# A change to a kernel

A Trainium2 kernel in raw Bass. Each change is traced through the code before it is run; then its result is given, and at the end why.

## The inputs

The reference program's inputs, by name, type and shape:

~~~text
x: float32 [1250, 1024]
src: int32 [21250]
dst: int32 [21250]
edge_weight: float32 [21250]
L0_gnn_bias: float32 [1024]
L1_gnn_rms_w: float32 [1024]
L1_gnn_W_down: float32 [1024, 256]
L1_gnn_Wl: float32 [256, 256]
L1_gnn_Wr: float32 [256, 256]
L1_gnn_att: float32 [4, 64]
L1_gnn_W_up: float32 [256, 1024]
L2_gnn_W: float32 [1024, 1024]
L2_gnn_b: float32 [1024]
L3_gnn_W_self0: float32 [1024, 1024]
L3_gnn_W_neigh0: float32 [1024, 1024]
L3_gnn_b0: float32 [1024]
L3_gnn_W_self1: float32 [1024, 1024]
L3_gnn_W_neigh1: float32 [1024, 1024]
L3_gnn_b1: float32 [1024]
~~~

## The kernel

This version passes the check below. Parts that the changes do not touch are left out, as marked.

~~~python
from contextlib import ExitStack
import concourse.bass as bass
from concourse import mybir
DT = mybir.dt
F32, F32R, BF16, I32 = DT.float32, DT.float32r, DT.bfloat16, DT.int32
ALU = mybir.AluOpType
ACT = mybir.ActivationFunctionType
AX = mybir.AxisListType
P = 128
NODES, EDGES = 1250, 21250
FEAT, HID, HEADS = 1024, 256, 4
HEAD_DIM = HID // HEADS
BLOCKS = -(-NODES // P)
ROWS = BLOCKS * P
KB = FEAT // P
HALF = 512
PAIR = 2 * P
PAIRS = -(-EDGES // PAIR)
SELF = PAIRS
QUADS = -(-PAIRS // 2)
TILES = 2 * (PAIRS + BLOCKS)
BATCH = -(-QUADS // BLOCKS)
BATCHES = -(-QUADS // BATCH)
BATCH_TILES = 4 * BATCH
STORED = BATCH_TILES * (BATCHES + BLOCKS)
PAD_NODE = ROWS - 1
NO_NODE = 4 * ROWS
FAR = 1000.0
EPS = 1e-5
RMS_EPS = 1e-6
SLOPE = 0.2
BOUND = 40.0
MASKED = -1.0e30
class Memory:
    def __init__(self, nc, ctx, stage):
        self.nc, self.ctx, self.stage, self.named = nc, ctx, stage, []
    def sb(self, name, shape, dtype=F32):
        return self.ctx.enter_context(self.nc.sbuf_tensor(f"{self.stage}_{name}", shape, dtype))
    def ps(self, name, shape):
        return self.ctx.enter_context(self.nc.psum_tensor(f"{self.stage}_{name}", shape, F32))
    def sem(self, name):
        self.named.append(self.ctx.enter_context(self.nc.semaphore(f"{self.stage}_{name}")))
# ... lines 43 to 57 stand in the diff
        iota_i = m.sb("iota_i", [P, ROWS], I32)
        node_i = m.sb("node_i", [P, BLOCKS], I32)
        row_i = m.sb("row_i", [P, 1], I32)
        dst_i = m.sb("dst_i", [P, TILES], I32)
        src_i = m.sb("src_i", [P, TILES], I32)
        first = m.sb("first", [P, BLOCKS])
        last = m.sb("last", [P, BLOCKS])
        rank = m.sb("rank", [P, 2])
        groups = [(g["pairs"], io["dst_by_pair"], PAIRS), (g["quads"], io["dst_by_quad"], QUADS)]
        dst_rows = [m.sb(f"dst_rows{n}", [P, d.shape[1]], I32) for n, (_, d, _) in enumerate(groups)]
        reach = [m.sb(f"reach{n}", [P, 2]) for n in range(2)]
        hit = [m.sb(f"hit{n}", [P, 2, BLOCKS]) for n in range(2)]
        found = [m.sb(f"found{n}", [P, P]) for n in range(2)]
        most = [m.sb(f"most{n}", [P, 1]) for n in range(2)]
        limits = [m.sb(f"limits{n}", [1, 2 * BLOCKS]) for n in range(2)]
        stores = m.sb("stores", [1, BLOCKS + 1])
        batches = m.sb("batches", [1, BLOCKS], I32)
        found_t = [m.ps(f"found_t{n}", [P, P]) for n in range(2)]
        most_t = [m.ps(f"most_t{n}", [1, P]) for n in range(2)]
        loaded, made, ident_step = (m.sem(n) for n in "loaded made ident_step".split())
        found_ready, found_turned, most_ready, most_turned = (
            m.sem(n) for n in "found_ready found_turned most_ready most_turned".split())
        block = m.block()
        @block.sync
        def _(sp):
            for (_, dram, _), tile in zip(groups, dst_rows):
                sp.dma_start(tile[:, :], dram).then_inc(loaded, 16)
            sp.dma_start(dst_i[:, :], io["dst_cols"]).then_inc(loaded, 16)
            sp.dma_start(src_i[:, :], io["src_cols"]).then_inc(loaded, 16)
            sp.dma_start(g["weight"][:, :], io["weight_cols"]).then_inc(loaded, 16)
        @block.gpsimd
        def _(pool):
            pool.iota(iota_i[:, :], pattern=[[1, ROWS]], base=0, channel_multiplier=0).then_inc(made, 1)
            pool.iota(node_i[:, :], pattern=[[P, BLOCKS]], base=0, channel_multiplier=1).then_inc(made, 1)
            pool.iota(row_i[:, :], pattern=[[0, 1]], base=0, channel_multiplier=1).then_inc(made, 1)
            pool.memset(g["ident"][:, :], 0.0).then_inc(ident_step, 1)
            pool.wait_ge(ident_step, 1)
            pool.affine_select(out=g["ident"][:, :], in_=g["ident"][:, :], compare_op=ALU.not_equal,
                               fill=1.0, base=0, pattern=[[-1, P]], channel_multiplier=1).then_inc(made, 1)
        @block.vector
        def _(dve):
            nc.vector.memset(g["eps"][:, :], EPS)
            nc.vector.memset(g["rms_eps"][:, :], RMS_EPS)
            nc.vector.memset(g["one"][:, :], 1.0)
            nc.vector.memset(g["src_index"][:, TILES:], 0)
            for n in range(2):
                nc.vector.memset(found[n][:, :], 0.0)
            dve.wait_ge(made, 4)
            nc.vector.tensor_copy(g["iota"][:, :], iota_i[:, :])
            nc.vector.tensor_copy(g["ident_r"][:, :], g["ident"][:, :])
            nc.vector.tensor_copy(g["ident_b"][:, :], g["ident"][:, :])
            nc.vector.tensor_copy(g["node"][:, :], node_i[:, :])
            nc.vector.tensor_scalar(rank[:, 0:1], row_i[:, :], -1.0, FAR, ALU.mult, ALU.add)
            nc.vector.tensor_scalar(rank[:, 1:2], row_i[:, :], 1.0, None, ALU.add)
            nc.vector.tensor_copy(first[:, :], iota_i[:, :].rearrange("p (b n) -> p b n", n=P)[:, :, 0])
            dve.drain()
            nc.vector.tensor_scalar(last[:, :], first[:, :], float(P - 1), None, ALU.add)
            dve.wait_ge(loaded, 16 * 5)
            nc.vector.tensor_copy(g["dst"][:, :], dst_i[:, :])
            nc.vector.tensor_copy(g["src"][:, :], src_i[:, :])
            nc.vector.tensor_copy(g["src_index"][:, 0:TILES], src_i[:, :])
            nc.vector.tensor_copy(g["weight_hi"][:, :], g["weight"][:, :])
            for n in range(2):
                nc.vector.tensor_reduce(reach[n][:, 0:1], dst_rows[n][:, :], AX.X, ALU.min)
                nc.vector.tensor_reduce(reach[n][:, 1:2], dst_rows[n][:, :], AX.X, ALU.max)
            dve.drain()
            nc.vector.tensor_tensor(g["weight_lo"][:, :], g["weight"][:, :],
                                    g["weight_hi"][:, :].bitcast(F32), ALU.subtract)
            for n in range(2):
                nc.vector.tensor_scalar(hit[n][:, 0, :], last[:, :], reach[n][:, 0:1], None, ALU.is_ge)
                nc.vector.tensor_scalar(hit[n][:, 1, :], first[:, :], reach[n][:, 1:2], None, ALU.is_le)
            dve.drain()
            for n in range(2):
                nc.vector.tensor_tensor(hit[n][:, 0, :], hit[n][:, 0, :], hit[n][:, 1, :], ALU.mult)
            dve.drain()
            for n in range(2):
                nc.vector.tensor_scalar(found[n][:, 0:BLOCKS], hit[n][:, 0, :], rank[:, 0:1], None, ALU.mult)
                nc.vector.tensor_scalar(found[n][:, BLOCKS:2 * BLOCKS], hit[n][:, 0, :], rank[:, 1:2], None,
# ... lines 136 to 140 left out
            for n, (table, _, size) in enumerate(groups):
# ... lines 142 to 144 left out
                dve.drain()
                nc.vector.tensor_scalar(limits[n][:, 0:BLOCKS], limits[n][:, 0:BLOCKS], float(size - 1), None,
                                        ALU.min)
                dve.drain()
                nc.vector.scalar_tensor_tensor(out=limits[n][:, BLOCKS:], in0=limits[n][:, 0:BLOCKS],
                                               scalar=1.0, in1=limits[n][:, BLOCKS:], op0=ALU.add, op1=ALU.max)
                dve.drain()
                nc.vector.tensor_copy(table[:, :], limits[n][:, :])
            dve.drain()
            nc.vector.memset(stores[:, 0:1], 0.0)
            nc.vector.memset(limits[1][:, 2 * BLOCKS - 1:], float(BATCH * BATCHES))
            dve.drain()
            nc.vector.tensor_scalar(limits[1][:, BLOCKS:], limits[1][:, BLOCKS:], 1.0 / BATCH,
                                    0.5 - 0.5 / BATCH, ALU.mult, ALU.add)
            dve.drain()
            nc.vector.tensor_copy(batches[:, :], limits[1][:, BLOCKS:])
            dve.drain()
            nc.vector.tensor_copy(limits[1][:, BLOCKS:], batches[:, :])
            dve.drain()
            for j in range(BLOCKS):
# ... lines 165 to 167 left out
                dve.drain()
            nc.vector.tensor_copy(g["stores"][:, :], stores[:, :])
        @block.tensor
# ... lines 171 to 185 left out
def build_graph(nc, g, wt_hi, wt_lo):
    SLOTS = 2
    with ExitStack() as ctx:
        m = Memory(nc, ctx, "build")
        src_hot = m.sb("src_hot", [P, SLOTS, ROWS], F32R)
        dst_hot = m.sb("dst_hot", [P, SLOTS, P], F32R)
        dst_whi = m.sb("dst_whi", [P, SLOTS, P], F32R)
        dst_wlo = m.sb("dst_wlo", [P, SLOTS, P], F32R)
        zero = m.sb("zero", [P, HALF], F32R)
# ... lines 195 to 199 left out
        zeroed = m.sem("zeroed")
# ... lines 201 to 204 left out
        summed = m.sem("summed")
        weight_out = m.sem("weight_out")
        weight_hi_out = m.sem("weight_hi_out")
        counts_out = m.sem("counts_out")
        turned = m.sem("turned")
        turn_out = m.sem("turn_out")
        turn_stored = m.sem("turn_stored")
        rooted = m.sem("rooted")
        WIDTHS = [(0, HALF), (HALF, HALF), (2 * HALF, ROWS - 2 * HALF)]
        block = m.block()
        PARTS = ((0, KB, True), (KB, BLOCKS, False))
        @block.sync
# ... lines 217 to 224 left out
        @block.vector
        def _(dve):
            nc.vector.memset(zero[:, :].bitcast(F32), 0.0).then_inc(zeroed, 1)
# ... lines 228 to 230 left out
            for j0, j1, with_weight in PARTS:
                with dve.Fori(j0, j1) as j:
                    first, end = pair_range(dve, g, j)
                    with dve.Fori(first, end) as i:
                        c = dve.snap(done)
                        for u in range(SLOTS):
# ... lines 237 to 258 left out
            dve.drain()
            nc.vector.reciprocal(g["inverse"][:, :], g["inverse"][:, :])
        @block.scalar
        def _(act):
# ... lines 263 to 266 left out
            for j0, j1, with_weight in PARTS:
                with act.Fori(j0, j1) as j:
                    if with_weight:
                        first, end = pair_range(act, g, j)
                        with act.Fori(first, end) as i:
                            c = act.snap(done)
                            for u in range(SLOTS):
# ... lines 274 to 290 left out
            act.drain()
            nc.scalar.activation(g["root"][:, :], g["degree"][:, :], ACT.Sqrt, bias=g["one"][:, :])\
                .then_inc(rooted, 1)
        @block.tensor
        def _(pe):
            pe.wait_ge(zeroed, 1)
            for u in range(SLOTS):
# ... lines 298 to 300 left out
            for j0, j1, with_weight in PARTS:
                with pe.Fori(j0, j1) as j:
                    first, end = pair_range(pe, g, j)
                    blocks = pe.snap(j + 1)
                    for a, w in WIDTHS:
                        nc.tensor.matmul(count_ps[:, a:a + w], zero[:, 0:P], zero[:, 0:w], start=True,
                                         stop=False, skip_group_check=True)
                    if with_weight:
                        pe.wait_ge(weight_out, blocks)
                        for a in (0, HALF):
                            nc.tensor.matmul(weight_ps[:, a:a + HALF], zero[:, 0:P], zero[:, :], start=True,
                                             stop=False, skip_group_check=True)
                    with pe.Fori(first, end) as i:
                        c = pe.snap(done)
                        for u in range(SLOTS):
# ... lines 316 to 330 left out
                    nc.tensor.matmul(count_ps[:, 0:P], zero[:, 0:P], zero[:, 0:P], start=False, stop=True,
# ... lines 332 to 371 left out
    run("late", BLOCKS - 1, 1, BLOCKS // 2)
def plain(engine, step):
    with engine.Fori(0, BLOCKS // 2) as i:
        n = engine.snap(i + 1)
        step(i * 2, 0, n)
        step(i * 2 + 1, 1, n)
def times16(engine, n):
    return 16 * n if isinstance(n, int) else engine.snap(n * 16)
def plus(engine, n, k):
    return n + k if isinstance(n, int) else engine.snap(n + k)
def rows(dram, tile):
    return dram[bass.ds(tile * P, P), :]
class Moves:
    def __init__(self, m):
        self.m, self.loads, self.store_of = m, [], None
    def free_when(self, tiles, free):
        self.loads = [(d, t, ready, free if t is tiles else f) for d, t, ready, f in self.loads]
    def load(self, name, dram, shape, dtype=F32):
        tiles = self.m.sb(name, [P, 2] + shape, dtype)
        ready, free = self.m.sems(f"{name}_ready"), self.m.sems(f"{name}_free")
        self.loads.append((dram, tiles, ready, free))
        return tiles, ready, free
    def store(self, name, dram):
        tiles = self.m.sb(name, [P, 2, FEAT])
        ready, stored = self.m.sems(f"{name}_ready"), self.m.sems(f"{name}_stored")
        self.store_of = (dram, tiles, ready, stored)
        return tiles, ready, stored
    def program(self, sp, weight):
        dram_out, out, ready_out, stored = self.store_of
        for u in range(2):
            sp.sem_inc(stored[u], 16)
        def load(tile, u, n):
            for dram, tiles, ready, free in self.loads:
                sp.wait_ge(free[u], n)
                dst = tiles[:, u]
                if len(dst.shape) == 3:
                    dst = dst.rearrange("p b n -> p (b n)")
                sp.dma_start(dst.bitcast(F32), rows(dram, tile)).then_inc(ready[u], 16)
        def store(tile, u, n):
            sp.wait_ge(ready_out[u], n)
            sp.dma_start(rows(dram_out, tile), out[:, u, :]).then_inc(stored[u], 16)
        load(0, 0, 1)
        load(1, 1, 1)
        weight.load(sp)
        with sp.Fori(1, BLOCKS // 2) as i:
            n = sp.snap(i + 1)
            before = sp.snap(i)
            for u in range(2):
                load(i * 2 + u, u, n)
                store(i * 2 - 2 + u, u, before)
        for u in range(2):
            store(BLOCKS - 2 + u, u, BLOCKS // 2)
# ... lines 424 to 430 stand in the diff
        self.lo = m.sb(f"{name}_lo", [P, blocks, width], F32R)
        self.raw = m.sb(f"{name}_raw", [P, self.SLOTS, width])
        self.raw_ready = m.sems(f"{name}_raw_ready", self.SLOTS)
        self.raw_free = m.sem(f"{name}_raw_free")
        self.hi_ready = m.sem(f"{name}_hi_ready")
    def load(self, sp):
        for k in range(self.blocks):
            if k >= self.SLOTS:
                sp.wait_ge(self.raw_free, k - self.SLOTS + 1)
            sp.dma_start(self.raw[:, k % self.SLOTS, :], self.dram[k * P:(k + 1) * P, :])\
                .then_inc(self.raw_ready[k % self.SLOTS], 16)
    def high(self, act, nc, blocks=None):
        for k in blocks or range(self.blocks):
            act.wait_ge(self.raw_ready[k % self.SLOTS], 16 * (k // self.SLOTS + 1))
            scale = 1.0 if self.scale is None else self.scale[:, k:k + 1]
            nc.scalar.activation(self.hi[:, k, :], self.raw[:, k % self.SLOTS, :], ACT.Copy, scale=scale)\
                .then_inc(self.hi_ready, 1)
    def low(self, dve, nc):
        for k in range(self.blocks):
            dve.wait_ge(self.hi_ready, k + 1)
            scale = 1.0 if self.scale is None else self.scale[:, k:k + 1]
            nc.vector.scalar_tensor_tensor(out=self.lo[:, k, :], in0=self.raw[:, k % self.SLOTS, :], scalar=scale,
                                           in1=self.hi[:, k, :].bitcast(F32), op0=ALU.mult,
                                           op1=ALU.subtract).then_inc(self.raw_free, 1)
    def wait(self, pe, k):
        pe.wait_ge(self.raw_free, k + 1)
class MadeWeight:
    def __init__(self, hi, lo):
        self.hi, self.lo, self.blocks = hi, lo, KB
    def load(self, sp):
        pass
    def high(self, act, nc):
        pass
    def low(self, dve, nc):
        pass
    def wait(self, pe, k):
        pass
def product(nc, out, hi, lo, split, width=FEAT):
    step = min(width, HALF)
    for k in range(split.blocks):
        split.wait(nc.tensor, k)
        for t, (x, w) in enumerate(((hi, split.hi), (hi, split.lo), (lo, split.hi))):
            for a in range(0, width, step):
                last = nc.tensor.matmul(out[:, a:a + step], x[:, k, :], w[:, k, a:a + step],
                                        start=(k == 0 and t == 0),
                                        stop=(k == split.blocks - 1 and t == 2))
    return last
class Norm:
    def __init__(self, m):
        self.stats = m.sb("ln_stats", [P, 2, 6])
        self.mean_var = m.sb("ln_mean_var", [P, 2])
        self.rstd = m.sb("ln_rstd", [P, 1])
        self.var_ready, self.std_ready = m.sem("ln_var_ready"), m.sem("ln_std_ready")
# ... lines 484 to 487 left out
    def program(self, dve, nc, out, x, n):
        for h in range(2):
            nc.vector.bn_stats(self.stats[:, h, :], x[:, h * HALF:(h + 1) * HALF])
        dve.drain()
# ... lines 492 to 494 left out
        dve.drain()
        return nc.vector.tensor_scalar(out, x, self.mean_var[:, 0:1], self.rstd[:, :], ALU.subtract,
                                       ALU.mult)
def dense_stage(nc, g, name, x_d, y_d, bias_d, weight_d=None, weight_parts=None, parts_out=None):
    with ExitStack() as ctx:
        m = Memory(nc, ctx, name)
# ... lines 501 to 512 left out
        bias_ready = m.sem("bias_ready")
# ... lines 514 to 521 left out
        block = m.block()
        @block.sync
# ... lines 524 to 526 left out
        @block.tensor
# ... lines 528 to 542 left out
        @block.scalar
# ... lines 544 to 558 left out
        @block.vector
        def _(dve):
# ... lines 561 to 574 left out
            def late(tile, u, n):
# ... lines 576 to 580 left out
                if norm:
                    dve.drain()
# ... lines 583 to 585 left out
                    dve.drain()
                    norm.program(dve, nc, y[:, u, :], y[:, u, :], whole).then_inc(y_ready[u], 1)
                else:
                    dve.drain()
                    dve.sem_inc(y_ready[u], 1)
            skewed(dve, early, late, lambda: w.low(dve, nc))
def graph_stage(nc, g, name, parts, y_d, weight_d, scale, kind, added_d=None, bias_d=None, x_d=None):
    with ExitStack() as ctx:
        m = Memory(nc, ctx, name)
# ... lines 595 to 602 left out
        if kind == "gcn":
            bias = m.sb("bias", [P, FEAT])
            bias_ready = m.sem("bias_ready")
# ... lines 606 to 612 left out
        mean_ready = m.sem("mean_ready")
        turned = m.sem("turned")
        hi_ready = m.sem("hi_ready")
        lo_ready = m.sem("lo_ready")
# ... lines 617 to 619 left out
        block = m.block()
        @block.sync
# ... lines 622 to 625 left out
        @block.tensor
# ... lines 627 to 670 left out
        @block.scalar
# ... lines 672 to 710 left out
        @block.vector
        def _(dve):
# ... lines 713 to 721 left out
            def step(tile, u, n):
# ... lines 723 to 731 left out
                if kind == "gcn":
# ... lines 733 to 736 left out
                    dve.drain()
                    nc.vector.scalar_tensor_tensor(out=out, in0=out, scalar=0.0, in1=x[:, u, :], op0=ALU.max,
                                                   op1=ALU.add).then_inc(x_free[u], 1)
                else:
# ... lines 741 to 744 left out
                    dve.drain()
# ... lines 746 to 751 left out
                dve.drain()
                norm.program(dve, nc, out, out, whole).then_inc(y_ready[u], 1)
            plain(dve, step)
def project_stage(nc, g, x_d, rms_d, down_d, left_d, right_d, xl_d, xr, dst_pairs_d, dst_all):
    with ExitStack() as ctx:
        m = Memory(nc, ctx, "project")
        rms_w = m.sb("rms_w", [P, KB])
        w = WeightSplit(m, "down", down_d, HID, scale=rms_w)
        KH = HID // P
# ... lines 761 to 776 left out
        names = "rms_ready turned squared hi_ready lo_ready multiplied down_ready down_turned dt_hi_ready " \
                "dt_lo_ready xl_whole xl_ready xr_ready"
        s = {n: m.sem(n) for n in names.split()}
        x_ready = m.sems("x_ready")
        xl_stored = m.sems("xl_stored")
        dst_ready = m.sem("dst_ready")
        PART = dst_all.shape[1] // (BLOCKS - 2)
        assert PART * (BLOCKS - 2) == dst_all.shape[1]
        block = m.block()
        @block.sync
# ... lines 787 to 809 left out
        @block.tensor
        def _(pe):
# ... lines 812 to 826 left out
            def multiply_down(tile, u, n):
                c = plus(pe, tile, 1)
                pe.wait_ge(s["dt_lo_ready"], c)
                pe.wait_ge(s["xr_ready"], c)
# ... lines 831 to 834 left out
        @block.scalar
        def _(act):
            load_table(nc, g, ACT.Sqrt)
            def split_high():
                act.wait_ge(s["rms_ready"], 16)
                for split in (w, left, right):
                    split.high(act, nc)
            def take_turned(tile, u, n):
# ... lines 843 to 848 left out
                act.drain()
# ... lines 850 to 862 left out
        @block.vector
        def _(dve):
            dve.sem_inc(s["xr_ready"], 1)
            def split_low():
                for split in (w, left, right):
                    split.low(dve, nc)
# ... lines 869 to 873 left out
            def scale_down(tile, u, n):
# ... lines 875 to 877 left out
                dve.drain()
# ... lines 879 to 883 left out
                nc.vector.tensor_tensor(dt_lo[:, :, :].rearrange("p b n -> p (b n)"), dt_ps[:, :],
                                        dt_hi[:, :, :].rearrange("p b n -> p (b n)").bitcast(F32),
                                        ALU.subtract).then_inc(s["dt_lo_ready"], 1)
            def take_xr(tile, u, n):
                dve.wait_ge(s["xl_whole"], plus(dve, tile, 1))
                nc.vector.tensor_copy(xr[:, bass.ds(tile, 1), :].rearrange("p b n -> p (b n)"), xr_ps[:, :])\
                    .then_inc(s["xr_ready"], 1)
            interleaved(dve, [("late", take_down), ("early", take_turned), ("late", take_xr),
                              ("early", scale_down)], split_low)
def attention_stage(nc, g, att_d, dst_all, xl_d, edge_xl_d, xr, mixed_d):
    KH = HID // P
    VISITS = BLOCKS * (QUADS + 1)
    with ExitStack() as ctx:
        m = Memory(nc, ctx, "attention")
        att = m.sb("att", [P, KH])
        ones = m.sb("ones", [P, P])
        att_wide = m.sb("att_wide", [P, HEADS, P], F32R)
        att_cols = m.sb("att_cols", [P, KH, HEADS])
        xr_hi = m.sb("xr_hi", [P, HID], F32R)
        xr_lo = m.sb("xr_lo", [P, HID], F32R)
        node_max = m.sb("node_max", [P, BLOCKS, HEADS])
        tile_max = m.sb("tile_max", [P, HEADS])
        zero = m.sb("zero", [P, HID + HEADS])
        inverse = m.sb("inverse", [P, HEADS])
        mixed = m.sb("mixed", [P, HID])
        index = m.sb("index", [P, BATCH_TILES], I32)
        fetched = m.sb("fetched", [P, BATCH_TILES, HID])
        def slots(name, shape, dtype=F32):
            return [m.sb(f"{name}{s}", shape, dtype) for s in range(2)]
        scores = slots("scores", [P, VISITS * 2, HEADS])
        got = slots("got", [P, 2, HID])
        hot_t = slots("hot_t", [P, PAIR], F32R)
        mask = slots("mask", [P, PAIR], BF16)
        scaled = slots("scaled", [P, KH * PAIR])
        bent = slots("bent", [P, KH * PAIR])
        bent_r = slots("bent_r", [P, KH * PAIR], F32R)
        back = slots("back", [P, 2, HID])
        hot_max = slots("hot_max", [P, PAIR])
        hot = slots("hot", [P, 2, P])
        shifted = slots("shifted", [P, 2, HEADS])
        weighted = slots("weighted", [P, 2, HID + HEADS])
        message_ps = [m.ps(f"message_ps{s}", [P, KH, PAIR]) for s in range(2)]
        spread_ps = [m.ps(f"spread_ps{s}", [P, HEADS, PAIR]) for s in range(2)]
        small_ps = m.ps("small_ps", [P, 2, HEADS])
        mix_ps = m.ps("mix_ps", [P, HID + HEADS])
        score_ps = [small_ps[:, :, :], mix_ps[:, 0:2 * HEADS].rearrange("p (u h) -> p u h", h=HEADS)]
        max_ps = [spread_ps[s][:, 0, 0:2 * HEADS].rearrange("p (u h) -> p u h", h=HEADS) for s in range(2)]
        a = {n: m.sems(f"a_{n}") for n in
             "got_ready hot_ready mask_ready message_ready scaled_ready bent_ready bent_r_ready spread_ready "
             "maxed score_kept".split()}
        b = {n: m.sems(f"b_{n}") for n in
             "back_ready hot_max_ready max_spread shift_ready exp_ready pool_weighted dve_weighted "
# ... lines 936 to 942 stand in the diff
            count = engine.alloc_register(f"quads_{engine.engine.name}_{nc.next_id()}")
            engine.reg_mov(count, 1)
            with engine.Fori(0, BLOCKS) as j:
                first = engine.value_load(g["quads"][0:1, bass.ds(j, 1)], min_val=0, max_val=QUADS - 1)
                end = engine.value_load(g["quads"][0:1, bass.ds(j + BLOCKS, 1)], min_val=1, max_val=QUADS)
                quads = engine.snap(count, min_val=1, max_val=BLOCKS * QUADS + 1)
                if begin:
                    begin(j)
                if early:
                    early(j, 1, engine.snap(j + SELF), engine.snap(quads + j, max_val=VISITS), True,
                          (engine.snap(first * 2, max_val=PAIRS - 2), quads))
                with engine.Fori(first, end) as q:
                    n0 = engine.snap(count, min_val=1, max_val=BLOCKS * QUADS)
                    pending = engine.snap(n0 + j, max_val=VISITS - 1)
                    n1 = engine.snap(n0 + j + 1, max_val=VISITS)
                    pair = engine.snap(q * 2, max_val=PAIRS - 2)
                    other = engine.snap(q * 2 + 1, max_val=PAIRS - 1)
                    if early:
                        early(j, 0, pair, n0, False, (other, n1))
                    if late:
                        late(j, 1, pending)
                    if early:
                        early(j, 1, other, n1, False, (engine.snap(q * 2 + 2, max_val=PAIRS),
                                                       engine.snap(n0 + 1, max_val=BLOCKS * QUADS + 1)))
                    if late:
                        late(j, 0, n0)
                    engine.reg_add(count, count, 1)
                if late:
                    quads = engine.snap(count, min_val=1, max_val=BLOCKS * QUADS + 1)
                    late(j, 1, engine.snap(quads + j, max_val=VISITS))
                if finish:
                    finish(j)
        def stores_of(engine, j):
            return [engine.value_load(g["stores"][0:1, bass.ds(k, 1)] if not isinstance(k, int) else
                                      g["stores"][0:1, k:k + 1], min_val=low, max_val=high)
                    for k, low, high in ((j, 0, BATCHES + BLOCKS), (j + 1, 1, BATCHES + BLOCKS))]
        def hot_by_edge(dve, tiles, free, ready):
            def make(s, pair, j, n):
                dve.wait_ge(free[s], n)
                nc.vector.tensor_scalar(tiles[s][:, :], dst_all[:, bass.ds(pair * PAIR, PAIR)],
                                        g["node"][:, bass.ds(j, 1)], None, ALU.is_equal)\
                    .then_inc(ready[s], 1)
            def ahead(j, s, pair, n, loops, following):
                if loops:
                    make(1, pair, j, n)
                make(1 - s, following[0], j, following[1])
            return ahead
        def weigh_tile(engine, s, u):
            return engine.tensor_tensor(weighted[s][:, u, 0:HID].rearrange("p (h d) -> p h d", h=HEADS),
# ... lines 992 to 998 stand in the diff
            sp.sem_inc(mixed_stored, 16)
            def load_pair(tiles, s, pair, ready):
                sp.dma_start(tiles[s][:, :, :], edge_xl_d[bass.ds(pair * PAIR, PAIR), :]
                             .rearrange("(u p) n -> p u n", p=P)).then_inc(ready[s], 16)
            def store_batches(j):
                first, end = stores_of(sp, j)
                with sp.Fori(first, end) as t:
                    got16 = sp.snap(t * 16 + 16)
                    for q in range(BATCH):
                        for k in range(4 * q, 4 * q + 4):
                            sp.wait_ge(gathered[k], got16)
                        sp.dma_start(edge_xl_d[bass.ds((t * BATCH + q) * 4 * P, 4 * P), :]
                                     .rearrange("(k p) n -> p k n", p=P), fetched[:, 4 * q:4 * q + 4, :])\
                            .then_inc(edges_stored[q], 16)
            def load(j, s, pair, n, loops, following):
                if loops:
                    stored16 = times16(sp, stores_of(sp, j)[1])
                    sp.wait_ge(a["message_ready"][s], n)
                    sp.dma_start(got[s][:, 0, :], rows(xl_d, j)).then_inc(a["got_ready"][s], 16)
                    for q in range(BATCH):
                        sp.wait_ge(edges_stored[q], stored16)
                    sp.sem_inc(batches_passed, 1)
                    return
                sp.wait_ge(a["message_ready"][s], n)
                load_pair(got, s, pair, a["got_ready"])
            visits(sp, early=load, begin=store_batches)
            def load_back(j, s, pair, n, loops, following):
                before = sp.snap(n - 1)
                sp.wait_ge(b["pool_weighted"][s], before)
                sp.wait_ge(b["dve_weighted"][s], before)
                if loops:
                    sp.dma_start(back[s][:, 0, :], rows(xl_d, j)).then_inc(b["back_ready"][s], 16)
                else:
                    load_pair(back, s, pair, b["back_ready"])
            def finish(j):
                sp.wait_ge(block_out, sp.snap(j + 2))
                sp.dma_start(rows(mixed_d, j), mixed[:, :]).then_inc(mixed_stored, 16)
            visits(sp, early=load_back, finish=finish)
# ... lines 1037 to 1046 stand in the diff
                for q in range(BATCH):
                    ks = range(4 * q, 4 * q + 4)
                    pool.wait_ge(edges_stored[q], before16)
                    pool.sem_inc(passed, 1)
                    pool.tensor_copy(index[:, 4 * q:4 * q + 4],
                                     g["src_index"][:, bass.ds(t * BATCH_TILES + 4 * q, 4)])\
                        .then_inc(index_ready, 1)
                    pool.wait_ge(index_ready, copied[q])
                    pool.sem_inc(passed, 1)
                    for k in ks:
                        pool.indirect_dma_start(fetched[:, k, :], None, xl_d,
                                                bass.IndirectOffsetOnAxis(index[:, k:k + 1], 0))\
                            .then_inc(gathered[k], 16)
            def weigh(j, s, n):
                more, n16 = plus(pool, n, 1), times16(pool, n)
                pool.wait_ge(b["exp_ready"][s], more)
                pool.wait_ge(b["back_ready"][s], n16)
                weigh_tile(nc.gpsimd, s, 0).then_inc(b["pool_weighted"][s], 1)
# ... lines 1065 to 1071 stand in the diff
                col = att[r:r + HEAD_DIM, k:k + 1]
                nc.vector.tensor_scalar(att_wide[r:r + HEAD_DIM, h, :], ones[r:r + HEAD_DIM, :], col, None,
                                        ALU.mult)
                nc.vector.tensor_copy(att_cols[r:r + HEAD_DIM, k, h:h + 1], col).then_inc(wide_ready, 1)
            nc.vector.memset(node_max[:, :, :], MASKED)
            for s in range(2):
                nc.vector.memset(back[s][:, :, :], 0.0)
                for sem in (a["maxed"], a["bent_ready"], b["shift_ready"]):
                    dve.sem_inc(sem[s], 1)
            dve.sem_inc(block_out, 1)
            dve.drain()
            dve.sem_inc(wide_ready, 1)
            def begin(j):
                block_xr = xr[:, bass.ds(j, 1), :].rearrange("p b n -> p (b n)")
                nc.vector.tensor_copy(xr_hi[:, :], block_xr)
                dve.drain()
                nc.vector.tensor_tensor(xr_lo[:, :], block_xr, xr_hi[:, :].bitcast(F32), ALU.subtract)\
                    .then_inc(xr_ready, 1)
            ahead = hot_by_edge(dve, hot_t, a["mask_ready"], a["hot_ready"])
            def bend(j, s, pair, n, loops, following):
                ahead(j, s, pair, n, loops, following)
                dve.wait_ge(a["spread_ready"][s], n)
                dve.wait_ge(a["scaled_ready"][s], n)
                nc.vector.tensor_tensor(bent[s][:, :], message_ps[s][:, :, :].rearrange("p k e -> p (k e)"),
                                        scaled[s][:, :], ALU.max).then_inc(a["bent_ready"][s], 1)
            def take_max(j, s, n):
                dve.wait_ge(a["spread_ready"][s], dve.snap(n + 1, max_val=VISITS + 1))
                nc.vector.tensor_reduce(tile_max[:, :], spread_ps[s][:, :, :], AX.X, ALU.max)
                dve.drain()
                block_max = node_max[:, bass.ds(j, 1), :].rearrange("p b h -> p (b h)")
                nc.vector.tensor_tensor(block_max, block_max, tile_max[:, :], ALU.max)\
                    .then_inc(a["maxed"][s], 1)
                dve.drain()
            visits(dve, early=bend, late=take_max, begin=begin)
            dve.sem_inc(maxima_whole, 1)
            ahead_max = hot_by_edge(dve, hot_max, b["max_spread"], b["hot_max_ready"])
            def shift_and_weigh(j, s, pair, n, loops, following):
                more, n16 = dve.snap(n + 1), times16(dve, n)
                ahead_max(j, s, pair, n, loops, following)
                dve.wait_ge(b["exp_ready"][s], n)
                dve.wait_ge(b["max_spread"][s], more)
                nc.vector.tensor_tensor(shifted[s][:, :, :], scores[s][:, bass.ds(n * 2 - 2, 2), :],
                                        max_ps[s], ALU.subtract)
                dve.drain()
                nc.vector.tensor_scalar(shifted[s][:, :, :], shifted[s][:, :, :], BOUND, None, ALU.min)\
                    .then_inc(b["shift_ready"][s], 1)
                dve.wait_ge(b["mixed_in"][s], n)
                for u in range(2):
                    nc.vector.tensor_scalar(hot[s][:, u, :], g["iota"][:, bass.ds(j * P, P)],
                                            g["dst"][:, bass.ds(pair * 2 + u, 1)], None, ALU.is_equal)
                dve.wait_ge(b["exp_ready"][s], more)
                dve.wait_ge(b["back_ready"][s], n16)
                weigh_tile(nc.vector, s, 1).then_inc(b["dve_weighted"][s], 1)
            def finish(j):
# ... lines 1126 to 1129 left out
                dve.drain()
                nc.vector.reciprocal(inverse[:, :], inverse[:, :])
                dve.drain()
# ... lines 1133 to 1138 left out
        @block.scalar
        def _(act):
            load_table(nc, g, ACT.Exp)
            for s in range(2):
                for sem in (a["mask_ready"], a["score_kept"], b["exp_ready"]):
                    act.sem_inc(sem[s], 1)
# ... lines 1145 to 1160 left out
            act.drain()
# ... lines 1162 to 1169 left out
        @block.tensor
        def _(pe):
            for s in range(2):
                for sem in (a["message_ready"], a["spread_ready"], b["max_spread"], b["mixed_in"]):
                    pe.sem_inc(sem[s], 1)
            pe.wait_ge(wide_ready, HEADS + 1)
            def messages(j, s, pair, n, loops, following):
# ... lines 1177 to 1181 left out
                pe.wait_ge(xr_ready, blocks)
# ... lines 1183 to 1195 left out
            def score(j, s, n):
# ... lines 1197 to 1205 left out
                for u in range(2):
                    for k in range(KH):
                        nc.tensor.matmul(score_ps[s][:, u, :],
                                         bent[s][:, k * PAIR + u * P:k * PAIR + (u + 1) * P],
                                         att_cols[:, k, :], start=(u == 0 and k == 0),
                                         stop=(u == 1 and k == KH - 1), skip_group_check=True)
                for h in range(HEADS):
                    k = h * HEAD_DIM // P
                    last = nc.tensor.matmul(spread_ps[s][:, h, :], att_wide[:, h, :],
                                            bent_r[s][:, k * PAIR:(k + 1) * PAIR], start=False,
                                            stop=(h % 2 == 1), skip_group_check=True)
                last.then_inc(a["spread_ready"][s], 1)
            visits(pe, early=messages, late=score)
            pe.wait_ge(maxima_whole, 1)
            pe.wait_ge(scores_whole, 1)
            def begin(j):
                pe.wait_ge(block_out, pe.snap(j + 1))
                nc.tensor.matmul(mix_ps[:, :], zero[:, 0:P], zero[:, :], start=True, stop=False,
                                 skip_group_check=True)
            def maxima(j, s, pair, n, loops, following):
                made = pe.snap(n + j, max_val=2 * VISITS) if s == 0 else n
                pe.wait_ge(b["hot_max_ready"][s], made)
                pe.wait_ge(b["shift_ready"][s], n)
                for u in range(2):
                    last = nc.tensor.matmul(max_ps[s][:, u, :], hot_max[s][:, u * P:(u + 1) * P],
                                            node_max[:, bass.ds(j, 1), :].rearrange("p b h -> p (b h)"),
                                            start=(u == 0), stop=(u == 1), skip_group_check=True)
                last.then_inc(b["max_spread"][s], 1)
            def mix(j, s, n):
                pe.wait_ge(b["pool_weighted"][s], n)
                pe.wait_ge(b["dve_weighted"][s], n)
                for u in range(2):
                    last = nc.tensor.matmul(mix_ps[:, :], hot[s][:, u, :], weighted[s][:, u, :],
                                            start=False, stop=False, skip_group_check=True)
                last.then_inc(b["mixed_in"][s], 1)
            def finish(j):
                nc.tensor.matmul(mix_ps[:, :], zero[:, 0:P], zero[:, :], start=False, stop=True,
                                 skip_group_check=True).then_inc(block_mixed, 1)
            visits(pe, early=maxima, late=mix, begin=begin, finish=finish)
def attention_out_stage(nc, g, mixed_d, up_d, x_d, y_d, parts):
    KH = HID // P
    with ExitStack() as ctx:
        m = Memory(nc, ctx, "attention_out")
        w = WeightSplit(m, "up", up_d, FEAT, blocks=KH)
        moves = Moves(m)
        mixed, mixed_ready, mixed_free = moves.load("mixed", mixed_d, [HID])
        x, x_ready, x_free = moves.load("x", x_d, [FEAT])
        y, y_ready, y_stored = moves.store("y", y_d)
        mt_hi = m.sb("mt_hi", [P, 2, KH, P], F32R)
        mt_lo = m.sb("mt_lo", [P, 2, KH, P], F32R)
        norm = Norm(m)
        mt_ps = [m.ps(f"mt_ps{u}", [P, HID]) for u in range(2)]
        y_ps = [m.ps(f"y_ps{u}", [P, FEAT]) for u in range(2)]
        hi_ready = m.sems("hi_ready")
        lo_ready = m.sems("lo_ready")
        multiplied = m.sems("multiplied")
        y_ps_free = m.sems("y_ps_free")
        part_ready = m.sems("part_ready")
        scaled = m.sb("scaled", [P, 2, FEAT])
        scaled_used = m.sems("scaled_used")
        block = m.block()
        @block.sync
        def _(sp):
            moves.program(sp, w)
        @block.tensor
        def _(pe):
            for u in range(2):
                pe.sem_inc(multiplied[u], 1)
                pe.sem_inc(mixed_free[u], 1)
            def turn(tile, u, n):
                pe.wait_ge(mixed_ready[u], times16(pe, n))
                for k in range(KH):
                    last = nc.tensor.transpose(mt_ps[u][:, k * P:(k + 1) * P],
                                               mixed[:, u, k * P:(k + 1) * P], g["ident"][:, :])
                last.then_inc(mixed_free[u], 1)
            def multiply(tile, u, n):
                pe.wait_ge(lo_ready[u], n)
                pe.wait_ge(y_ps_free[u], n)
                product(nc, y_ps[u], mt_hi[:, u], mt_lo[:, u], w)\
                    .then_inc(multiplied[u], 1)
            skewed(pe, turn, multiply)
        @block.scalar
        def _(act):
            load_table(nc, g, ACT.Sqrt)
            def early(tile, u, n):
                act.wait_ge(mixed_free[u], plus(act, n, 1))
                act.wait_ge(multiplied[u], n)
                nc.scalar.activation(mt_hi[:, u].rearrange("p b n -> p (b n)"), mt_ps[u][:, :], ACT.Copy)\
                    .then_inc(hi_ready[u], 1)
            for u in range(2):
                act.sem_inc(part_ready[u], 1)
            def late(tile, u, n):
                norm.root(act, nc, g, plus(act, tile, 1))
                act.wait_ge(y_ready[u], n)
                act.wait_ge(scaled_used[u], n)
                nc.scalar.activation(scaled[:, u, :], y[:, u, :], ACT.Copy,
                                     scale=g["root"][:, bass.ds(tile, 1)])
                act.drain()
                nc.scalar.activation(parts[0][:, bass.ds(tile, 1), :].rearrange("p b n -> p (b n)"),
                                     scaled[:, u, :], ACT.Copy).then_inc(part_ready[u], 1)
            skewed(act, early, late, lambda: w.high(act, nc))
        @block.vector
        def _(dve):
            for u in range(2):
                dve.sem_inc(y_ps_free[u], 1)
                dve.sem_inc(x_free[u], 1)
            def early(tile, u, n):
                dve.wait_ge(hi_ready[u], n)
                nc.vector.tensor_tensor(mt_lo[:, u].rearrange("p b n -> p (b n)"), mt_ps[u][:, :],
                                        mt_hi[:, u].rearrange("p b n -> p (b n)").bitcast(F32),
                                        ALU.subtract).then_inc(lo_ready[u], 1)
            def late(tile, u, n):
                more = plus(dve, n, 1)
                n16 = times16(dve, n)
                out = y[:, u, :]
                dve.wait_ge(y_stored[u], n16)
# ... lines 1322 to 1326 left out
                dve.drain()
# ... lines 1328 to 1330 left out
        @block.gpsimd
# ... lines 1332 to 1341 left out
def graph_layers(nc, io, out):
# ... lines 1343 to 1348 left out
    with ExitStack() as ctx:
        m = Memory(nc, ctx, "all")
# ... lines 1351 to 1364 left out
        with ExitStack() as edges:
# ... lines 1366 to 1385 left out
            with ExitStack() as inner:
# ... lines 1387 to 1391 left out
                attention_stage(nc, g, io["att_cols"], dst_all, xl_d, edge_xl_d, xr, mixed_d)
        m = Memory(nc, ctx, "layers")
# ... lines 1394 to 1405 left out
def kernel(**inputs):
# ... lines 1407 to 1420 left out
    arrays = {
# ... lines 1422 to 1429 left out
        "att_cols": columns(np.asarray(inputs["L1_gnn_att"]).reshape(-1)),
# ... lines 1431 to 1442 left out
~~~

## The check

Each version is built for the chip and then run in the instruction-level simulator with its race detector on. The run must end, and the outputs must be finite and agree with the reference within bounds. A version can fail by a data race, a semaphore race, a deadlock, NaN or inf, wrong values, a read of memory that it has not written, or a refusal by the build. The simulator fills memory that was never written with NaN and refuses most reads of bytes that still belong to an earlier tile.

## Change 1, to the kernel above

~~~diff
--- before.py
+++ after.py
@@ -43,15 +43,15 @@
         return self.named[-1]
     def sems(self, name, n=2):
         return [self.sem(f"{name}{i}") for i in range(n)]
-    def block(self):
+    def block(self, gpsimd_dma=False):
         self.ctx.callback(self.clear)
-        return self.ctx.enter_context(self.nc.Block())
+        return self.ctx.enter_context(self.nc.Block(no_gpsimd_drain=not gpsimd_dma))
     def clear(self):
         numbers = sorted(sem.num for sem in self.named)
         ends = [n for n in numbers if n + 1 not in numbers]
         for first, last in zip([n for n in numbers if n - 1 not in numbers], ends):
             self.nc.gpsimd.sem_clear(range(first, last + 1))
-        self.nc.all_engine_barrier()
+        self.nc.all_engine_barrier(sem_only=True)
 def setup(nc, io, g):
     with ExitStack() as ctx:
         m = Memory(nc, ctx, "setup")
@@ -424,7 +424,7 @@
         for u in range(2):
             sp.wait_ge(stored[u], 16 * (BLOCKS // 2 + 1))
 class WeightSplit:
-    SLOTS = 3
+    SLOTS = 4
     def __init__(self, m, name, dram, width, blocks=KB, scale=None):
         self.dram, self.width, self.blocks, self.scale = dram, width, blocks, scale
         self.hi = m.sb(f"{name}_hi", [P, blocks, width], F32R)
@@ -936,7 +936,7 @@
              "mixed_in".split()}
         gathered = g["gathered"]
         edges_stored, index_ready = m.sems("edges_stored", BATCH), m.sem("index_ready")
-        loaded, zeroed, wide_ready, xr_ready = (m.sem(n) for n in "loaded zeroed wide_ready xr_ready".split())
+        loaded, wide_ready, xr_ready = (m.sem(n) for n in "loaded wide_ready xr_ready".split())
         block_mixed, block_out, mixed_stored, maxima_whole, scores_whole, passed, batches_passed = (
             m.sem(n) for n in "block_mixed block_out mixed_stored maxima_whole scores_whole passed batches_passed".split())
         def visits(engine, early=None, late=None, begin=None, finish=None):
@@ -992,7 +992,7 @@
                                         back[s][:, u, :].rearrange("p (h d) -> p h d", h=HEADS),
                                         weighted[s][:, u, HID:].unsqueeze(2)
                                         .to_broadcast([P, HEADS, HEAD_DIM]), ALU.mult)
-        block = m.block()
+        block = m.block(gpsimd_dma=True)
         @block.sync
         def _(sp):
             sp.dma_start(att[:, :], att_d).then_inc(loaded, 16)
@@ -1037,10 +1037,6 @@
             sp.wait_ge(mixed_stored, 16 * (BLOCKS + 1))
         @block.gpsimd
         def _(pool):
-            pool.memset(ones[:, :], 1.0).then_inc(zeroed, 1)
-            pool.memset(att_wide[:, :, :].bitcast(F32), 0.0).then_inc(zeroed, 1)
-            pool.memset(att_cols[:, :, :], 0.0).then_inc(zeroed, 1)
-            pool.memset(zero[:, :], 0.0).then_inc(zeroed, 1)
             with pool.Fori(0, stores_of(pool, BLOCKS - 1)[1]) as t:
                 before16 = pool.snap(t * 16)
                 copied = [pool.snap(t * BATCH + q + 1) for q in range(BATCH)]
@@ -1065,7 +1061,11 @@
             visits(pool, late=weigh)
         @block.vector
         def _(dve):
-            dve.wait_ge(zeroed, 4)
+            nc.vector.memset(ones[:, :], 1.0)
+            nc.vector.memset(att_wide[:, :, :].bitcast(F32), 0.0)
+            nc.vector.memset(att_cols[:, :, :], 0.0)
+            nc.vector.memset(zero[:, :], 0.0)
+            dve.drain()
             dve.wait_ge(loaded, 16)
             for h in range(HEADS):
                 r, k = h * HEAD_DIM % P, h * HEAD_DIM // P
~~~

### Trace

1. The diff, hunk by hunk.
- `Memory.block` takes `gpsimd_dma=False` and passes `no_gpsimd_drain=not gpsimd_dma` to `nc.Block`. By this argument every stage but attention is touched, at block end.
- `clear` ends with `all_engine_barrier(sem_only=True)`.
- `WeightSplit.SLOTS` goes from 3 to 4. This touches `raw`, `raw_ready`, and the moduli in `load`, `high` and `low`.
- `attention_stage` loses the semaphore `zeroed`.
- `attention_stage` opens its block with `gpsimd_dma=True`.
- Four memsets (`ones`, `att_wide`, `att_cols`, `zero`) leave the Pool program.
- The same four appear at the head of the vector program, followed by `dve.drain()`. The wait `zeroed >= 4` goes.

2. Exit order. `self.ctx.callback(self.clear)` is registered before `enter_context(self.nc.Block(...))`, so the stack closes the block first and runs `clear` second. Tensors and semaphores entered before `m.block()` are released after that. The weaker barrier therefore stands after the block's own ending. Could an engine enter the next stage and increment a reused semaphore before `sem_clear`? The barrier still makes each engine wait for Pool, which issues `sem_clear` first. Between block end and this barrier stand only semaphore operations, so no data write starts there that a drain would have caught. What remains is whatever is still in flight on Pool once its end drain is gone.

3. Pool work by stage. Without a drain, Pool's last compute instruction is complete only where something waits on its semaphore, because an increment attached to an engine instruction fires on completion.
- Setup: three iotas and `affine_select` each do `.then_inc(made, 1)`, and the `ident` memset increments `ident_step`. `made` reaches 4 and `dve.wait_ge(made, 4)` takes it. The memset is covered by `pool.wait_ge(ident_step, 1)`. Nothing of Pool's is pending when DVE leaves the block.
- Build, dense, graph, project: the printed decorators are sync, tensor, scalar and vector, with no `@block.gpsimd`. No Pool work is seen.
- Attention: this block has `indirect_dma_start` and is the one given `gpsimd_dma=True`, so its ending is unchanged. In addition PE waits on `pool_weighted`, and SP waits on `gathered`.
- Attention out: `@block.gpsimd` exists and its body is left out.

4. Attention out, further. ACT writes `scaled`, drains, and writes `parts[0]` with `.then_inc(part_ready[u], 1)`. It reuses `scaled` after `act.wait_ge(scaled_used[u], n)`. Each slot has five visits, n = 1..5. If the first credit is a `sem_inc`, ACT's wait at n = 5 needs only the completion of visit 4. The fifth `scaled_used` increment in each slot has no printed waiter. Does the hidden body close with a wait, or does the block ending still cover compute? The deciding lines are left out, and how the builder words the ending is not shown. This stays open as a risk of a race on `parts` or on the cleared semaphore.

5. `SLOTS = 4`, blocks = 8. `load`: k = 0..3 issue at once into slots 0..3. k = 4 waits `raw_free >= 1`, k = 5 waits 2, and k = 7 waits 4. `high`: k = 0..3 wait for 16 on `raw_ready[0..3]`, while k = 4..7 wait for 32. `low(k)` waits `hi_ready >= k + 1`, reads slot k % 4, and then increments `raw_free`. The DMA for k = 4 therefore starts after both readers of slot 0: `high(0)` through `hi_ready`, and `low(0)` itself. Can the wait for 16 on `raw_ready[0]` be met by a mixture of two DMAs? The second DMA on it is issued only after `raw_free >= 1`, which follows ACT's passage of that wait. One DMA is in flight per semaphore, as the Trainium skill asks for in-flight slots.

6. `SLOTS = 4`, blocks = 2 (`left`, `right` and `up`). k = 0, 1 use slots 0 and 1, with no free wait. Slots 2 and 3 are never written and never read, since `high` and `low` range over `self.blocks`. `raw_ready` has four semaphores, sized from `self.SLOTS`. Calls of `high` with an explicit `blocks` range lie in hidden lines. An extra slot only lets loads run further ahead, so a range chosen for three slots still finds its loads issued.

7. Space. Growth is width × 4 bytes, which is 4096 bytes per partition at FEAT and 1024 at 256. The graph stage holds hi and lo of 32 KiB each, raw of 16 KiB, and parts and graph matrices whose shapes are hidden. The total cannot be formed against about 208 KiB, so a modest risk remains. One more semaphore per split is offset in attention by the loss of `zeroed`; 256 exist.

8. The moved memsets. Operands: `ones` is [128,128] fp32, `att_wide` is bitcast to F32 as 4×128, `att_cols` is 2×4, and `zero` is 260 wide. All are in SBUF and written by VectorE, which is legal. `build_graph` uses the same form on its F32R `zero`.

9. Order on DVE. Next come `dve.drain()` and `dve.wait_ge(loaded, 16)`, then `tensor_scalar(att_wide[r:r+64, h, :], ones[...], col)` and `tensor_copy(att_cols...)`. Is a same-engine write then read safe here? The skill says consecutive DVE ops alone are not safe, but an explicit drain lies between them, so all four memsets have finished. For heads 0..3, r = 0, 64, 0, 64 and k = 0, 0, 1, 1. Each head writes disjoint parts.

10. Other readers. PE reads `zero`, `att_wide` and `att_cols`. It waits `wide_ready >= HEADS + 1` = 5, made of four copies plus `dve.sem_inc(wide_ready, 1)`, which follows a second `dve.drain()`. Five needs every one of these increments, so that drain covers the `tensor_scalar` writes, which have no increment of their own. Both PE passes, including `begin`'s use of `zero`, come after it.

11. Removed from Pool. Its first instruction is now the gather loop. At t = 0, `before16` = 0 passes at once; `index` comes from `src_index`, written in setup, and the gather reads `xl_d` from the previous stage, behind a block end. The memsets gated none of these, and their bytes are no longer touched by Pool. The removed wait `zeroed >= 4` guarded DVE's use of these tiles and, through `wide_ready`, PE's. No printed line names `zeroed` in attention any more; the one in `build_graph` is its own.

12. Cycles. DVE no longer depends on Pool at the start, so one edge is gone and none is added.

13. Weighing. The slot change and the memset move close on printed lines. The riskiest new access is PE's read of `att_wide` and `zero`, closed by `pe.wait_ge(wide_ready, HEADS + 1)` behind the second drain. Open points are the last Pool writes of attention out without an end drain, and SBUF space with the 4 KiB larger `raw`. Neither follows from a printed line, so a pass is expected, with reserve.

Verdict before the run: it passes the check (chance of passing: 66 in 100).

### Result

The version failed with a semaphore race.

~~~text
SemaphoreRace: Pool (I-3630) clears semaphore 160:attention_out_scaled_used1 from 6 to 0 but is not ordered after these increments of it, which may then land after it:
  Pool (I-3596) (incremented it to 6)
~~~

## Trying a fix

Step 4 names it: Pool I-3596 is slot 1's fifth `scaled_used` completion, reaching 6 with the credit, and Pool's own clear I-3630 is not ordered after it. ACT must wait for 6, `BLOCKS // 2 + 1`, on both slots; the drainless ending can stay.

~~~diff
--- before.py
+++ after.py
@@ -1305,4 +1305,6 @@
                                      scaled[:, u, :], ACT.Copy).then_inc(part_ready[u], 1)
             skewed(act, early, late, lambda: w.high(act, nc))
+            for u in range(2):
+                act.wait_ge(scaled_used[u], BLOCKS // 2 + 1)
         @block.vector
         def _(dve):
~~~

`BLOCKS` is 10, so the wait asks for 6, the very value the message shows before the clear. ACT then reaches the block ending only after Pool's last completion in each slot, and the clear follows that ending. No space or semaphore is added. If slot 0 ended below 6 the run would deadlock, but both slots have five visits. A hidden Pool increment on another semaphore is the remaining risk, a small one. Chance of passing: 87 in 100.

The patched version passed the check.

The run bears out that the sixth count of `scaled_used1` was what the clear had to wait for. The message names slot 1 alone and the patch waits on both slots, so the run does not show that slot 0 needed its wait. Pool's program in this block is left out, so it is inferred that six is the starting credit and five visits. The patch cures the fault and keeps the drainless ending, at the price of holding ACT at its end for Pool's last visit. `m.block(gpsimd_dma=True)` on this block is another place to mend. The patched version was not run on a chip.

## Why change 1 failed

The deciding rule is in the message: issuing `sem_clear` later on Pool does not complete an earlier Pool instruction. The Trainium skill agrees: the sequencer waits for dispatch, while a drain waits for an idle engine. Going by the name of the argument, plain `nc.Block()` kept that drain before. By that rule a chip is exposed too: a late increment would leave a stale count in a semaphore number that a later stage may reuse (not run).

The trace in hindsight. Step 4 reached the right place and then left it open, and step 13 weighed it as a reserve.

The assumption that tipped it was that the block ending might "still cover compute". The printed argument is `no_gpsimd_drain=not gpsimd_dma`, and the block has a `@block.gpsimd` program, yet it is opened without the flag. Step 3 had already stated the test, that Pool's last compute instruction is complete only where something waits on its semaphore. The last increment fails that test.

Step 2 asked whether another engine might increment before `sem_clear`. It did not ask whether the clear follows Pool's own pending increments, though it ended on "whatever is still in flight on Pool". Its judgement that the weaker barrier is harmless fits the patched version, which keeps it.

The counts in step 5 and the drains in steps 9 and 10 hold. Step 7 slips on a side point: `attention_stage` makes no `WeightSplit`, so the loss of `zeroed` there offsets none of the semaphores added per split in other stages; this had no part in the failure.

To carry over. When a change drops Pool's drain at block end, compare the final count of each semaphore that Pool compute increments with the highest count anyone waits for. Unless a drain or another wait orders it, a last increment that nobody waits for is not ordered before Pool's own `sem_clear`, whether or not the block issues DMAs from Pool.
